# A change to a kernel

A Trainium2 kernel in raw Bass. Each change is traced through the code before it is run; then its result is given, and at the end why.

## The inputs

From the reference program:

~~~python
kernel_name = 'mk_early_fusion_d1_tok_img768_r4_66c0dc'
~~~

The reference program's inputs, by name, type and shape:

~~~text
x: float32 [16, 3, 128, 128]
txt: float32 [16, 32, 192]
L0_tok_conv_w: float32 [192, 3, 16, 16]
L0_tok_conv_b: float32 [192]
L0_tok_wq: float32 [192, 192]
L0_tok_bq: float32 [192]
L0_tok_wk: float32 [192, 192]
L0_tok_bk: float32 [192]
L0_tok_wv: float32 [192, 192]
L0_tok_bv: float32 [192]
L0_tok_wo: float32 [192, 192]
L0_tok_bo: float32 [192]
L0_attn_W_in: float32 [192, 768]
L0_attn_conv_w: float32 [4, 1, 384]
L0_attn_conv_b: float32 [384]
L0_attn_W_x: float32 [384, 80]
L0_attn_W_dt: float32 [48, 384]
L0_attn_b_dt: float32 [384]
L0_attn_A_log: float32 [384, 16]
L0_attn_D_param: float32 [384]
L0_attn_W_out: float32 [384, 192]
L0_ffn_w_in: float32 [1024, 192]
L0_ffn_g_in: float32 [192]
L0_ffn_w_out: float32 [192, 512]
L0_ffn_g_out: float32 [512]
~~~

## The kernel

This version passes the check below. Parts that the changes do not touch are left out, as marked.

~~~python
from contextlib import ExitStack
import math
import concourse.bass as bass
from concourse import mybir
F32 = mybir.dt.float32
BF16 = mybir.dt.bfloat16
ALU = mybir.AluOpType
ACT = mybir.ActivationFunctionType
AX = mybir.AxisListType
NB, NP, NT = 16, 64, 32
L = NP + NT
D = 192
# ... lines 13 to 18 stand in the diff
DI, CT = 384, 3
NS = 16
RANK = 48
HB = NB // 2
HT = HB * L
FH = 512
KW = 4
MAGIC = 12582912.0
LN_EPS, RMS_EPS, Q_EPS = 1e-5, 1e-6, 1e-5
HALF_LN_GUARD = 0.5 * 12.0 * math.log(10.0)
A_LOG_TOP = 80.0
QB = 4
QT = QB * L
NTL = QT // 128
# ... lines 33 to 53 left out
FFN.update(silu=15)
# ... lines 55 to 104 left out
    last, of, before = {}, {}, {}
# ... lines 106 to 109 left out
        before[key] = last[of[key]][2] if of[key] in last else None
        last[of[key]] = (left, i, key)
    return of, before
BANK_OF, BEFORE = banks_of_jobs()
def early_fusion(nc, x_cols, txt, cw, vec96, wq, wk, wv, wo, bo, vec128, w_in, w_xd, w_xbc, w_dt, w_out,
                 f_in, f_out, g_in, g_out, cst, out):
    bc_dram = nc.dram_tensor("bc_rows", (NQ, NS, 2, QT), F32).ap()
    with ExitStack() as ctx:
        def sb(name, shape, dt=F32):
            return ctx.enter_context(nc.sbuf_tensor(name, shape, dt))
        sems = {}
        def sem(name):
# ... lines 122 to 129 stand in the diff
        alog = v128[:, 21:69]
        Aneg = sb("Aneg", [128, NS, CT])
        Ahalf = sb("Ahalf", [128, NS, CT])
        edge = sb("edge", [128, CT])
        guard = sb("guard", [128, 1])
        magic = sb("magic", [128, 2])
        minus_half = sb("minus_half", [128, NTL])
        minus_one = sb("minus_one", [128, NTL])
# ... lines 138 to 144 stand in the diff
        w_out_sb = sb("w_out_sb", [128, CT, D])
        f_in_q = sb("f_in_q", [F, 2, 2 * FH], BF16)
        f_out_q = sb("f_out_q", [128, 4, D], BF16)
        g_in_bc = sb("g_in_bc", [128, D])
        g_out_bc = sb("g_out_bc", [128, FH])
        ones = sb("ones", [128, 128])
        wsum = sb("wsum", [128, 2])
        wmean = sb("wmean", [128, 2])
        wscale = sb("wscale", [128, 2])
        bst = sb("bst", [128, NTL, 6])
        bmv = sb("bmv", [128, NTL, 2])
        warm = sb("warm", [128, 3])
        rstd = sb("rstd", [128, NTL])
        nmr = sb("nmr", [128, NTL])
        h = sb("h", [128, NQ * NTL, D])
        bc = sb("bc", [128, BLOCK, PAIR, 2, QT])
        keep = sb("keep", [128, HALF])
# ... lines 162 to 168 stand in the diff
            if at is not None:
                used[0] = at
            a = used[0]
            used[0] += n
            assert used[0] <= BIG, used[0]
            return big[0:lanes, a:a + n]
        def tile3(n=CT, at=None):
            return carve(n * QT, at=at).rearrange("p (m t) -> p m t", m=n)
        used[0] = SLOTS
        u, delta, later, du, sres = ([None, None] for _ in range(5))
        for s in range(2):
            u[s], delta[s], later[s], du[s], sres[s] = (tile3() for _ in range(5))
        gR = carve(GRING * PW, at=RINGS).rearrange("p (s t) -> p s t", s=GRING)
        vR = carve(VRING * PW).rearrange("p (s t) -> p s t", s=VRING)
        pres = tile3(at=MIX)
        xn = carve(NTL * D).rearrange("p (i c) -> p i c", i=NTL)
        xnT = carve(2 * QT, F).rearrange("p (m t) -> p m t", m=2)
        xdbc = carve(QT, F)
# ... lines 187 to 196 stand in the diff
        prob = carve(2 * 768).rearrange("p (s c) -> p s c", s=2)
        pT = carve(2 * 768, at=REST).rearrange("p (s g q) -> p s g q", s=2, g=6)
        vbd = carve(NB * 6 * 34).rearrange("p (b g c) -> p b g c", b=NB, g=6)
        ao = carve(2 * D).rearrange("p (s c) -> p s c", s=2)
# ... lines 201 to 208 stand in the diff
        yf = carve(NTL * FH).rearrange("p (i c) -> p i c", i=NTL)
        st = carve(NQ * 20 * NTL).rearrange("p (s k i) -> p s k i", s=NQ, k=20)
        dst = carve(NTL * 6).rearrange("p (i c) -> p i c", i=NTL)
        dmv = carve(NQ * NTL * 2).rearrange("p (s i c) -> p s i c", s=NQ, i=NTL)
        qTb = carve(NTL * 128, F).bitcast(BF16).rearrange("p (i m t) -> p i m t", i=NTL, m=2)
        sq = carve(2 * FH // 2).bitcast(BF16).rearrange("p (s c) -> p s c", s=2)
        y2T = carve(NTL * 4 * 128 // 2).bitcast(BF16).rearrange("p (s g t) -> p s g t", s=NTL, g=4)
        def tiles(q, i=slice(0, NTL)):
            return h[:, NTL * q:NTL * (q + 1)][:, i]
        def part(slots, q, m=slice(0, CT)):
            return slots[q % 2][:, m]
        PS = ctx.enter_context(nc.psum_tensor("PS", [128, 8 * 512], F32))
        def bank(i, n=1):
            return PS[:, 512 * i:512 * (i + n)]
        y_sum = bank(0)[:, 0:QT]
        def states(g):
            return bank(1 + 2 * (g % 2), 2)[:, 0:PW]
        def state_of(g, e):
# ... lines 227 to 232 stand in the diff
            return g % BLOCK in VECTOR_C[g // QSTEPS]
        def count(vector, g):
            return sum(on_vector(k) == vector for k in range(g + 1))
        def rows_of(g, s):
            return bc[:, g % BLOCK, :, s, :]
        def pair(ap):
            return ap.rearrange("p (e t) -> p e t", e=PAIR)
        values_out, turned_out = bank(4)[:, 0:HEADS * (HD + 1)], bank(4)[0:F, 256:512]
        project_out = bank(5)[:, 0:2 * D]
        def job_bank(*key):
            return bank(BANK_OF[key])
# ... lines 244 to 256 left out
                engine.wait_ge(sem("c_pool"), count(False, g))
        def delta_of(q, m):
            return m + 1 if q == 0 else CT + q
        LOADS = {"x1": 1, "cw": 1, "v": 4, "qkv": 3, "wo": 1, "txt": 9, "ffn": 2, "mix": 5, "g": 2}
        block = ctx.enter_context(nc.Block())
        @block.sync
        def _(sp):
            def load(name, dst, src):
                sp.dma_start(dst, src).then_inc(sem("ld_" + name), 16)
# ... lines 266 to 272 stand in the diff
            load("qkv", wq_sb, wq)
            load("qkv", wk_sb, wk)
            load("qkv", wv_sb, wv)
            load("wo", wo_sb, wo)
            load("ffn", f_in_raw, f_in.rearrange("p m n -> p (m n)"))
            load("ffn", f_out_raw, f_out.rearrange("p m n -> p (m n)"))
            parts = h[:, :, :].rearrange("p (q i) d -> p q i d", i=NTL)
            text = txt.rearrange("(q b) l d -> b l q d", b=QB)
            for i, rows, n in ((0, 0, 64), (0, 96, 32), (1, 0, 32), (1, 64, 64), (2, 32, 64)):
                load("txt", parts[rows:rows + n, :, i, :], bo.unsqueeze(0).unsqueeze(0).broadcast_to([n, NQ, D]))
            for b, i, rows in ((0, 0, 64), (1, 1, 32), (2, 2, 0), (3, 2, 96)):
                load("txt", parts[rows:rows + NT, :, i, :], text[b])
            load("mix", w_in_sb[:, :, :], w_in)
            sp.wait_ge(sem("w_x_set"), 1)
            load("mix", w_x_sb[:, :, 0:RANK], w_xd)
            load("mix", w_x_sb[:, :, 64:F], w_xbc)
            load("mix", w_dt_sb[:, :], w_dt)
            load("mix", w_out_sb[:, :, :], w_out)
            load("g", g_in_bc[:, :], g_in.partition_broadcast(128))
            load("g", g_out_bc[:, :], g_out.partition_broadcast(128))
            def store(q, j):
                sp.wait_ge(sem("left_f2"), ORDINAL["f2", q, j])
                t = slice(2, 3) if j else slice(0, 2)
                sp.dma_start(out[QB * q:QB * (q + 1)].rearrange("b l d -> (b l) d").rearrange("(i p) d -> p i d", p=128)[:, t],
                             tiles(q, t)).then_inc(sem("out_stored"), 16)
# ... lines 298 to 300 left out
                    sp.wait_ge(sem("s_ps"), PAIRS)
# ... lines 302 to 319 left out
        def _(pool):
            P = nc.gpsimd
# ... lines 322 to 325 left out
                pool.wait_ge(sem("pool_chain"), chain[0])
            link(P.memset(minus_half[:, :], -0.5))
            link(P.memset(minus_one[:, :], -1.0))
            P.memset(w_x_sb[:, :, RANK:64], 0.0).then_inc(sem("w_x_set"), 1)
            link(P.memset(vbd, 0.0))
            link(P.memset(aoT, 0.0))
            link(P.memset(vbd[0:64, :, :, HD:HD + 1], 1.0))
            P.memset(vbd[64:128, :, :, 2 * HD + 1:2 * HD + 2], 1.0).then_inc(sem("vbd_set"), 1)
# ... lines 334 to 347 stand in the diff
                link(P.tensor_tensor(rstd[:, :], rstd[:, :], minus_half[:, :], ALU.pow))
                link(P.tensor_tensor(nmr[:, :], bmv[:, :, 0], rstd[:, :], ALU.mult))
                P.tensor_scalar(nmr[:, :], nmr[:, :], -1.0, 0.0, ALU.mult, ALU.add).then_inc(sem("norm_b"), 1)
            def times_u(q, m=slice(0, CT)):
                job_left(pool, "dt", q, m if q == 0 else CT - 1)
                P.tensor_tensor(part(du, q, m), part(delta, q, m), part(u, q, m), ALU.mult).then_inc(sem("du_ready"), 1)
            def edges(q, m):
                pool.wait_ge(sem("later_ready"), CT * q + m + 1)
                pool.wait_ge(sem("du_ready"), delta_of(q, m))
                pool.wait_ge(sem("edge_ready"), 1)
                P.tensor_tensor(part(delta, q, m).rearrange("p (b l) -> p b l", b=QB)[:, :, 0], ones[:, 0:QB],
                                edge[:, m:m + 1].broadcast_to([128, QB]), ALU.mult).then_inc(sem("edges_in"), 1)
            def times_b(g):
# ... lines 361 to 367 left out
                P.tensor_tensor(pair(vR[:, g % VRING]), part(du, q, m).unsqueeze(1).broadcast_to([128, PAIR, QT]),
                                rows_of(g, 0), ALU.mult).then_inc(sem("v_ready"), 1)
            def times_c(g):
                pool.wait_ge(sem("guarded"), count(False, g))
                v = pair(vR[:, g % VRING])
                P.tensor_tensor(v, v, rows_of(g, 1), ALU.mult).then_inc(sem("c_pool"), 1)
            def root_in(q):
                S = st[:, q]
                pool.wait_ge(sem("var_ready"), q + 1)
                link(P.tensor_scalar(S[:, 2], dmv[:, q, :, 1], 1.0 + RMS_EPS, RMS_EPS * LN_EPS, ALU.mult, ALU.add))
                ins = P.tensor_tensor(S[:, 2], S[:, 2], minus_half[:, :], ALU.pow)
# ... lines 379 to 382 left out
            def center(q):
                if q:
                    job_here(pool, "q1", q - 1, 1)
                P.tensor_tensor(xq, tiles(q), dmv[:, q, :, 0:1].broadcast_to([128, NTL, D]),
                                ALU.subtract).then_inc(sem("centered"), 1)
            def gain_in(q):
                pool.wait_ge(sem("ld_g"), 16 * LOADS["g"])
                pool.wait_ge(sem("centered"), q + 1)
                P.tensor_tensor(xq, xq, g_in_bc[:, :].unsqueeze(1).broadcast_to([128, NTL, D]), ALU.mult
                                ).then_inc(sem("xg_ready"), 1)
            def scale_in(q):
                S = st[:, q]
                pool.wait_ge(sem("max_in"), q + 1)
                link(P.tensor_tensor(S[:, 4], S[:, 3], S[:, 2], ALU.mult))
                link(P.tensor_scalar(S[:, 4], S[:, 4], Q_EPS, 1.0, ALU.max, ALU.mult))
                link(P.tensor_tensor(S[:, 5], S[:, 4], minus_one[:, :], ALU.pow))
                link(P.tensor_tensor(S[:, 6], S[:, 5], S[:, 2], ALU.mult))
                P.tensor_scalar(S[:, 6], S[:, 6], 127.0, 0.0, ALU.mult, ALU.add).then_inc(sem("q1_scale"), 1)
                P.tensor_scalar(S[:, 8], S[:, 4], wmean[:, 0:1], 1.0 / 127.0, ALU.mult, ALU.mult).then_inc(sem("in_scale"), 1)
            def gain_out(q, b):
                pool.wait_ge(sem("sq_done"), NTL * q + b + 1)
                P.tensor_tensor(yf[:, b], yf[:, b], g_out_bc[:, :], ALU.mult).then_inc(sem("yg_ready"), 1)
            def mean_square(q):
                S = st[:, q]
                pool.wait_ge(sem("in_scale"), q + 1)
                link(P.tensor_tensor(S[:, 12], S[:, 8], S[:, 8], ALU.mult))
                pool.wait_ge(sem("sq_done"), NTL * q + NTL)
                link(P.tensor_tensor(S[:, 11], S[:, 12], S[:, 9], ALU.mult))
                link(P.tensor_scalar(S[:, 11], S[:, 11], 1.0 / FH, RMS_EPS, ALU.mult, ALU.add))
                link(P.tensor_tensor(S[:, 11], S[:, 11], minus_half[:, :], ALU.pow))
                ins = P.tensor_tensor(S[:, 12], S[:, 11], S[:, 8], ALU.mult)
# ... lines 414 to 417 left out
            def scale_out(q):
                S = st[:, q]
                pool.wait_ge(sem("max_done"), NTL * (q + 1))
                link(P.tensor_tensor(S[:, 13], S[:, 12], S[:, 10], ALU.mult))
                link(P.tensor_scalar(S[:, 13], S[:, 13], Q_EPS, 1.0, ALU.max, ALU.mult))
                link(P.tensor_tensor(S[:, 14], S[:, 13], minus_one[:, :], ALU.pow))
                link(P.tensor_scalar(S[:, 15], S[:, 14], 127.0, 0.0, ALU.mult, ALU.add))
                P.tensor_tensor(S[:, 15], S[:, 15], S[:, 12], ALU.mult).then_inc(sem("q2_scale"), 1)
                P.tensor_scalar(S[:, 16], S[:, 13], wmean[:, 1:2], 1.0 / 127.0, ALU.mult, ALU.mult
# ... lines 427 to 474 left out
                beside(g)
                if g < STEPS and not on_vector(g):
                    times_c(g)
        @block.tensor
        def _(pe):
            def mm(o_, l_, r_, start, stop):
                return pe.matmul(o_, l_, r_, start=start, stop=stop)
            pe.wait_ge(sem("ld_cw"), 16 * LOADS["cw"])
# ... lines 483 to 535 stand in the diff
                if p:
                    pe.wait_ge(sem("pT_sb"), p)
                for g in range(6):
                    ins = pe.transpose(bank(2, 2)[:, 128 * g:128 * g + 128], prob[:, p % 2, 128 * g:128 * g + 128],
                                       ident)
                ins.then_inc(sem("pT_ps"), 1)
            def values(p):
# ... lines 543 to 549 stand in the diff
                for b2 in range(2):
                    for g in range(6):
                        ins = mm(values_out[64 * b2:64 * b2 + 64, 34 * g:34 * g + 34],
                                 pT[:, p % 2, g, 64 * b2:64 * b2 + 64], vbd[:, 2 * p + b2, g, :], True, True)
                ins.then_inc(sem("o_ps"), 1)
            def turn_out(p):
                pe.wait_ge(sem("ao_ready"), p + 1)
                if p:
                    pe.wait_ge(sem("aoT_sb"), p)
                for m in range(2):
                    ins = pe.transpose(turned_out[:, 128 * m:128 * m + 128], ao[:, p % 2, F * m:F * (m + 1)], ident)
                ins.then_inc(sem("aoT_ps"), 1)
            def project(p):
# ... lines 563 to 568 left out
                for k, i in enumerate((1, 2) if p % 2 else (0,)):
                    for m in range(2):
                        ins = mm(project_out[:, D * k:D * (k + 1)], turned_all[:, m, 128 * i:128 * (i + 1)], wo_sb[:, m, :],
# ... lines 572 to 587 left out
            def turn(q):
                pe.wait_ge(sem("xn_ready"), q + 1)
                for m in range(2):
                    o_ = begin("turn", q, m)
                    for i in range(NTL):
                        ins = pe.transpose(o_[0:F, 128 * i:128 * (i + 1)], xn[:, i, F * m:F * (m + 1)], ident)
                    done(ins, "turn")
            def in_proj(kind, q, j):
# ... lines 596 to 598 left out
                o_ = begin(kind, q, j)
                c = 128 * j + (DI if kind == "z" else 0)
                for m in range(2):
                    ins = mm(o_[:, 0:QT], w_in_sb[:, m, c:c + 128], xnT[:, m, :], m == 0, m == 1)
                done(ins, kind)
            def conv(q, j):
# ... lines 605 to 607 left out
                o_ = begin("cv", q, j)[:, 0:QT].rearrange("p (b l) -> p b l", b=QB)
                xi = pres[:, j].rearrange("p (b l) -> p b l", b=QB)
                pe.matmul(o_, diagW[:, j, KW, :], ones[:, 0:L].unsqueeze(1).broadcast_to([128, QB, L]), start=True, stop=False,
                          skip_group_check=True)
                for s in range(KW):
                    ins = pe.matmul(o_[:, :, s:L], diagW[:, j, KW - 1 - s, :], xi[:, :, 0:L - s], start=False,
                                    stop=s == KW - 1, skip_group_check=True)
                done(ins, "cv")
            def x_proj(q):
# ... lines 617 to 620 left out
                o_ = begin("x", q, 0)
                for m in range(CT):
                    ins = mm(o_[0:F, 0:QT], w_x_sb[:, m, :], part(u, q, m), m == 0, m == CT - 1)
                done(ins, "x")
            def dt_proj(q, m):
                job_left(pe, "x", q, 0)
                o_ = begin("dt", q, m)
                done(mm(o_[:, 0:QT], w_dt_sb[:, 128 * m:128 * m + 128], xd, True, True), "dt")
            def warm_up(n):
                for _ in range(n):
                    mm(bank(0)[:, 0:QT], ident, ident.unsqueeze(1).broadcast_to([128, NTL, 128]), True, True)
            def out_part(q):
                pe.wait_ge(sem("yg_done"), CT * q + CT - 1)
                for j in range(2):
                    o_ = begin("out", q, j)
                    for k, i in enumerate((2,) if j else (0, 1)):
                        for m in range(CT - 1):
                            pe.matmul(o_[:, D * k:D * (k + 1)], part(sres, q, m)[:, 128 * i:128 * (i + 1)],
                                      w_out_sb[:, m, :], start=k == 0 and m == 0, stop=False, skip_group_check=True)
            def out_rest(q, j):
                pe.wait_ge(sem("yg_done"), CT * (q + 1))
                o_ = job_bank("out", q, j)
                for k, i in enumerate((2,) if j else (0, 1)):
                    ins = pe.matmul(o_[:, D * k:D * (k + 1)], part(sres, q, CT - 1)[:, 128 * i:128 * (i + 1)],
                                    w_out_sb[:, CT - 1, :], start=False, stop=True, skip_group_check=True)
                done(ins, "out")
            def out_proj(q, j):
                pe.wait_ge(sem("yg_done"), CT * (q + 1))
                o_ = begin("out", q, j)
                for k, i in enumerate((2,) if j else (0, 1)):
                    for m in range(CT):
                        ins = mm(o_[:, D * k:D * (k + 1)], part(sres, q, m)[:, 128 * i:128 * (i + 1)], w_out_sb[:, m, :],
                                 m == 0, m == CT - 1)
                done(ins, "out")
            def turn_q1(q, j):
# ... lines 656 to 659 left out
                o_ = begin("q1", q, j)[0:F, :].rearrange("p (b m t) -> p b m t", b=2, m=2)
                for k, i in enumerate((2,) if j else (0, 1)):
                    for m in range(2):
                        ins = pe.transpose(o_[:, k, m, :], xq[:, i, F * m:F * (m + 1)], ident)
                done(ins, "q1")
            def ffn_in(kind, q, b):
                job_left(pe, "q1", q, b // 2)
                o_ = begin(kind, q, b)
                c = FH if kind == "gate" else 0
                for m in range(2):
                    ins = mm(o_, qTb[:, b, m, :], f_in_q[:, m, c:c + FH], m == 0, m == 1)
                done(ins, kind)
            def turn_q2(q, b):
# ... lines 673 to 676 left out
                o_ = begin("q2", q, b)
                for g in range(4):
                    ins = pe.transpose(o_[:, 128 * g:128 * (g + 1)], yq[:, b, 128 * g:128 * g + 128], ident)
                done(ins, "q2")
            def ffn_out(q, j):
# ... lines 682 to 687 left out
                o_ = begin("f2", q, j)
                for k, i in enumerate((2,) if j else (0, 1)):
                    for g in range(4):
                        ins = mm(o_[:, D * k:D * (k + 1)], y2T[:, i, g, :], f_out_q[:, g, :], g == 0, g == 3)
                done(ins, "f2")
            def sum_y(g):
                q, m, j = place(g)
                if j == 0:
                    if g:
                        pe.wait_ge(sem("yg_done"), g // BLOCK)
                    pe.matmul(y_sum, diagD[:, m, :], part(u, q, m), start=True, stop=False, skip_group_check=True)
                summed_ready(pe, g)
                for e in range(PAIR):
                    ins = pe.matmul(y_sum, eighth[:, :], vR[:, g % VRING, QT * e:QT * (e + 1)], start=False, stop=True,
                                    skip_group_check=True)
# ... lines 703 to 778 left out
        @block.scalar
        def _(act):
            A = nc.scalar
            act.dma_start(cw_sb, cw).then_inc(sem("ld_cw"), 16)
            act.wait_ge(sem("ld_v"), 16 * LOADS["v"])
            av = Aneg[:, :, :].rearrange("p n m -> p (n m)")
            act.wait_ge(sem("alog_ready"), 1)
            A.activation(av, av, ACT.Exp).then_inc(sem("expA"), 1)
            at = 0
# ... lines 788 to 803 stand in the diff
                    act.wait_ge(sem("qkv_ps"), at + 1)
                    for par in range(2):
                        lanes = slice(64 * par, 64 * par + 64)
# ... lines 807 to 813 stand in the diff
                act.wait_ge(sem("norm_b"), q + 1)
                if q:
                    job_here(act, "turn", q - 1, 1)
                for i in range(NTL):
                    ins = A.activation(xn[:, i, :], tiles(q, i), ACT.Identity, bias=nmr[:, i:i + 1], scale=rstd[:, i:i + 1])
                ins.then_inc(sem("xn_ready"), 1)
            def turned(q):
                for m in range(2):
                    job_here(act, "turn", q, m)
                    A.activation(xnT[:, m, :], job_bank("turn", q, m)[0:F, 0:QT], ACT.Copy).then_inc(sem("left_turn"), 1)
            def first_tap(q, j):
                job_here(act, "xi", q, j)
                A.activation(part(u, q, j), job_bank("xi", q, j)[:, 0:QT], ACT.Identity, bias=convb[:, j:j + 1],
                             scale=convw[:, j, KW - 1:KW]).then_inc(sem("tap_ready"), 1)
            def xi_out(q, j):
# ... lines 829 to 831 left out
                A.activation(pres[:, j, :], job_bank("xi", q, j)[:, 0:QT], ACT.Copy).then_inc(sem("left_xi"), 1)
            def tanh_u(q, j):
# ... lines 834 to 836 left out
                A.activation(part(du, q, j), job_bank("cv", q, j)[:, 0:QT], ACT.Tanh, scale=0.5).then_inc(sem("tu_ready"), 1)
            def tanh_z(q, j):
# ... lines 839 to 841 left out
                A.activation(part(sres, q, j), job_bank("z", q, j)[:, 0:QT], ACT.Tanh, scale=0.5).then_inc(sem("tz_ready"), 1)
            def tanh_first():
                job_left(act, "xi", 0, CT - 1)
                A.activation(part(du, 0), part(u, 0), ACT.Tanh, scale=0.5).then_inc(sem("tu_first"), 1)
            def x_out(q):
# ... lines 847 to 849 left out
                A.activation(xdbc[:, :], job_bank("x", q, 0)[0:F, 0:QT], ACT.Identity, scale=0.5).then_inc(sem("left_x"), 1)
# ... lines 851 to 854 left out
            def softplus(q, m):
                job_here(act, "dt", q, m)
                A.activation(part(delta, q, m), job_bank("dt", q, m)[:, 0:QT], ACT.Softplus, bias=bdt[:, m:m + 1]
                             ).then_inc(sem("left_dt"), 1)
            def decay(g):
# ... lines 860 to 864 left out
                for e in range(PAIR):
                    ins = A.activation(state_of(g, e), part(delta, q, m), ACT.Exp, scale=Aneg[:, PAIR * j + e, m:m + 1])
                ins.then_inc(sem("a_ready"), 1)
            def guards(g):
# ... lines 869 to 872 left out
                for e in range(PAIR):
                    ins = A.activation(
                        gR[:, g % GRING, QT * e:QT * (e + 1)].rearrange("p (b l) -> p b l", b=QB)[:, :, 0:L - 1],
                        lt[:, :, 1:L], ACT.Tanh, bias=guard[:, :], scale=Ahalf[:, PAIR * j + e, m:m + 1])
                ins.then_inc(sem("g_ready"), 1)
            def quant_in(q):
                act.wait_ge(sem("q1_scale"), q + 1)
                for b in range(2 if q == LAST else NTL):
                    ins = A.activation(xq[:, b, :], xq[:, b, :], ACT.Identity, bias=magic[:, 0:1],
# ... lines 882 to 884 left out
            def q1_out(q):
                if q:
                    job_here(act, "up", q - 1, NTL - 1)
                for j in range(2):
                    job_here(act, "q1", q, j)
                    t = slice(2, 3) if j else slice(0, 2)
                    A.activation(qTb[:, t].rearrange("p i m t -> p (i m t)"),
                                 job_bank("q1", q, j)[0:F, 0:256 if j else 512], ACT.Identity, bias=magic[0:F, 1:2]
                                 ).then_inc(sem("left_q1"), 1)
            def silu_gate(q, b):
# ... lines 895 to 899 left out
                A.activation(sg[:, b, :], job_bank("gate", q, b), ACT.Silu, scale=st[:, q, 8, b:b + 1]
                             ).then_inc(sem("left_gate"), 1)
            def square(q, b):
# ... lines 903 to 905 left out
                A.activation(sq[:, b % 2], yf[:, b, :], ACT.Square, accum_out=st[:, q, 9, b:b + 1]
                             ).then_inc(sem("sq_done"), 1)
            def quant_out(q, b):
                act.wait_ge(sem("q2_scale"), q + 1)
                job_left(act, "up", q, NTL - 1)
                A.activation(yq[:, b, :], yf[:, b, :], ACT.Identity, bias=magic[:, 0:1], scale=st[:, q, 15, b:b + 1]
                             ).then_inc(sem("q2_ready"), 1)
            def q2_out(q, b):
# ... lines 914 to 916 left out
                A.activation(y2T[:, b].rearrange("p g t -> p (g t)"), job_bank("q2", q, b), ACT.Identity,
                             bias=magic[:, 1:2]).then_inc(sem("left_q2"), 1)
            def beside(g):
# ... lines 920 to 937 left out
                for q in due("center", g):
                    if q == LAST:
                        A.activation(warm[:, 2:3], v128[:, 0:1], ACT.Silu)
# ... lines 941 to 953 left out
                for half in range(2):
                    for q in due("quant_out%d" % half, g):
                        if q < LAST:
                            quant_out(q, 2 * half)
                            if half == 0:
                                quant_out(q, 1)
                        elif half == 0:
                            quant_out(q, 0)
                for half in range(2):
                    for q in due("q2_out%d" % half, g):
                        if q < LAST:
                            q2_out(q, 2 * half)
                            if half == 0:
                                q2_out(q, 1)
                        elif half == 0:
                            q2_out(q, 0)
            for i in range(PAIRS + 3):
# ... lines 971 to 974 left out
                if i == 8:
                    tanh_first()
                    A.activation(warm[:, 0:1], v128[:, 0:1], ACT.Softplus)
                    x_out(0)
                p = i - 1
                if 0 <= p < PAIRS:
# ... lines 981 to 983 left out
                    A.activation(pT[:, p % 2].rearrange("p g q -> p (g q)"), bank(2, 2)[:, 0:768], ACT.Copy
                                 ).then_inc(sem("pT_sb"), 1)
                p = i
                if p < PAIRS:
                    act.wait_ge(sem("s_read"), p + 1)
                    A.activation(prob[:, p % 2], prob[:, p % 2], ACT.Exp, scale=float(HD) ** -0.5
                                 ).then_inc(sem("p_ready"), 1)
                p = i - 2
                if 0 <= p < PAIRS:
                    act.wait_ge(sem("aoT_ps"), p + 1)
                    if p:
                        act.wait_ge(sem("wo_ps"), p)
                    for m in range(2):
# ... lines 997 to 1003 stand in the diff
                if i == 6:
                    first_tap(0, 0)
                    first_tap(0, 1)
                if i == 8:
                    for m in range(CT):
                        softplus(0, m)
                    A.activation(warm[:, 1:2], v128[:, 0:1], ACT.Exp)
            for g in range(FIRST_STEP, 0):
# ... lines 1012 to 1025 left out
        def _(dve):
# ... lines 1027 to 1042 left out
            for m in range(CT):
                V.tensor_scalar(diagD[:, m, :], ident, dpar[:, m:m + 1], 0.25, ALU.mult, ALU.mult)
            V.tensor_scalar(eighth[:, :], ident, 0.125, None, ALU.mult)
            for m in range(CT):
                for k in range(KW):
                    V.tensor_scalar(diagW[:, m, k, :], ident, convw[:, m, k:k + 1], None, ALU.mult)
                ins = V.tensor_scalar(diagW[:, m, KW, :], ident, convb[:, m:m + 1], None, ALU.mult)
            ins.then_inc(sem("taps_set"), 1)
            dve.wait_ge(sem("ld_ffn"), 16 * LOADS["ffn"])
            V.tensor_reduce(wsum[0:F, 0:1], f_in_raw, AX.X, ALU.add, apply_absolute_value=True)
# ... lines 1053 to 1061 left out
            V.tensor_scalar(wmean[:, 0:1], bank(7)[:, 0:1], 1.0 / (2 * FH * D), Q_EPS, ALU.mult, ALU.max)
            V.tensor_scalar(wmean[:, 1:2], bank(7)[:, 1:2], 1.0 / (FH * D), Q_EPS, ALU.mult, ALU.max
                            ).then_inc(sem("wmean_ready"), 1)
            dve.wait_ge(sem("wmean_ready"), 1)
            link(V.reciprocal(wscale[:, :], wmean[:, :]))
            for raw, n, lanes, i, quantized in ((f_in_raw, 2048, F, 0, f_in_q[:, :, :]), (f_out_raw, 768, 128, 1, f_out_q[:, :, :])):
                tmp = f_tmp[0:lanes, 0:n]
                link(V.tensor_scalar(tmp, raw, wscale[0:lanes, i:i + 1], MAGIC, ALU.mult, ALU.add))
                link(V.tensor_scalar(tmp, tmp, MAGIC, -1.0, ALU.subtract, ALU.max))
# ... lines 1071 to 1085 stand in the diff
                dve.wait_ge(sem("o_ps"), p + 1)
                link(V.reciprocal(rden[:, p % 2, :], ov[:, :, HD]))
                if p >= 2:
                    dve.wait_ge(sem("aoT_ps"), p - 1)
                V.tensor_tensor(ao[:, p % 2].rearrange("p (h d) -> p h d", d=HD), ov[:, :, 0:HD],
                                rden[:, p % 2, :].unsqueeze(2).broadcast_to([128, HEADS, HD]), ALU.mult
                                ).then_inc(sem("ao_ready"), 1)
            def add_bo(p):
                dve.wait_ge(sem("wo_ps"), p + 1)
                if p == 0:
                    dve.wait_ge(sem("ld_txt"), 16 * LOADS["txt"])
                here = tiles(p // 2, slice(1, 3) if p % 2 else slice(0, 1))
                n = 2 if p % 2 else 1
                V.tensor_tensor(here, project_out[:, 0:D * n].rearrange("p (i c) -> p i c", i=n), here, ALU.add
                                ).then_inc(sem("h_sb"), 1)
            def spread_b(q):
# ... lines 1102 to 1104 left out
                for b in range(NTL):
                    ins = V.bn_stats(bst[:, b, :], tiles(q, b))
# ... lines 1107 to 1166 left out
            def add_out(q, j):
                job_here(dve, "out", q, j)
                here = tiles(q, slice(2, 3) if j else slice(0, 2))
                n = 1 if j else 2
                V.tensor_tensor(here, job_bank("out", q, j)[:, 0:D * n].rearrange("p (i c) -> p i c", i=n), here, ALU.add
                                ).then_inc(sem("left_out"), 1)
            def spread(q):
                job_left(dve, "out", q, 1)
                for b in range(NTL):
                    ins = V.bn_stats(dst[:, b, :], tiles(q, b))
                link(ins)
                for b in range(NTL):
                    ins = V.bn_aggr(dmv[:, q, b, :], dst[:, b, :])
                ins.then_inc(sem("var_ready"), 1)
            def center_last(q):
# ... lines 1182 to 1184 left out
                for b in range(NTL):
                    ins = V.scalar_tensor_tensor(xq[:, b, :], tiles(q, b), dmv[:, q, b, 0:1], g_in_bc[:, :],
                                                 ALU.subtract, ALU.mult)
# ... lines 1188 to 1215 left out
            def q2_out_last(q, b):
                job_here(dve, "q2", q, b)
                V.tensor_scalar(y2T[:, b].rearrange("p g t -> p (g t)"), job_bank("q2", q, b), MAGIC, None, ALU.subtract
# ... lines 1219 to 1236 left out
            def finish(q, j):
                job_here(dve, "f2", q, j)
                dve.wait_ge(sem("out_scale"), q + 1)
                for k, i in enumerate((2,) if j else (0, 1)):
                    ins = V.scalar_tensor_tensor(tiles(q, i), job_bank("f2", q, j)[:, D * k:D * (k + 1)],
                                                 st[:, q, 16, i:i + 1], tiles(q, i), ALU.mult, ALU.add)
# ... lines 1243 to 1341 left out
def _lay_out(x, txt, L0_tok_conv_w, L0_tok_conv_b, L0_tok_wq, L0_tok_bq, L0_tok_wk, L0_tok_bk, L0_tok_wv, L0_tok_bv,
# ... lines 1343 to 1345 left out
    import numpy as np
    def tiles(w, k):
        w = np.asarray(w)
        return np.ascontiguousarray(w.reshape(k, w.shape[0] // k, -1).transpose(1, 0, 2))
    def cols(v, k):
        v = np.asarray(v)
        return v.reshape(k, -1).T
    x_cols = np.asarray(x).reshape(16, 3, 8, 16, 8, 16).transpose(1, 3, 5, 0, 2, 4).reshape(6, 128, 2, 512)
    wv_t = np.asarray(L0_tok_wv).T.reshape(192, 6, 2, 16).transpose(0, 2, 1, 3).reshape(192, 192)
    W_x = np.asarray(L0_attn_W_x)
# ... lines 1356 to 1372 stand in the diff
                                  a_log], 1),
        "w_in": tiles(L0_attn_W_in, 2),
        "w_xd": tiles(W_x[:, 0:48], 3),
        "w_xbc": tiles(W_x[:, 48:80], 3),
        "w_dt": np.asarray(L0_attn_W_dt),
        "w_out": tiles(L0_attn_W_out, 3),
        "f_in": tiles(np.asarray(L0_ffn_w_in).T, 2),
        "f_out": tiles(np.asarray(L0_ffn_w_out).T, 4),
        "g_in": np.asarray(L0_ffn_g_in),
        "g_out": np.asarray(L0_ffn_g_out),
        "cst": np.concatenate([eye, 0.5 * eye, heads], 1),
    }
def kernel(**inputs):
# ... lines 1386 to 1391 left out
    for name, a in _lay_out(**inputs).items():
        a = _np.ascontiguousarray(a)
        arrays[f"in_{name}_dram"] = a
        args.append(nc.dram_tensor(f"in_{name}_dram", a.shape, _mybir.dt.from_np(a.dtype), kind="ExternalInput").ap())
    out = nc.dram_tensor("out_0_dram", (16, 96, 192), _mybir.dt.float32, kind="ExternalOutput").ap()
# ... lines 1397 to 1399 left out
~~~

## The check

Each version is built for the chip and then run in the instruction-level simulator with its race detector on. The run must end, and the outputs must be finite and agree with the reference within bounds. A version can fail by a data race, a semaphore race, a deadlock, NaN or inf, wrong values, a read of memory that it has not written, or a refusal by the build. The simulator fills memory that was never written with NaN and refuses most reads of bytes that still belong to an earlier tile.

## Change 1, to the kernel above

~~~diff
--- before.py
+++ after.py
@@ -13,6 +13,9 @@
 F = 96
 HEADS, HD = 12, 16
 HPT = F // HD
+C1 = D - 128
+H0, H1 = 128 // HD, C1 // HD
+QK = D + 128 + 128
 KT = 6
 PAIRS = NB // 2
 GP = 512
@@ -122,8 +125,8 @@
             if name not in sems:
                 sems[name] = ctx.enter_context(nc.semaphore(name))
             return sems[name]
-        CST = sb("cst_sb", [128, 134])
-        ident, headmask = CST[:, 0:128], CST[0:F, 128:134]
+        CST = sb("cst_sb", [128, 128 + HEADS])
+        ident, headmask = CST[:, 0:128], CST[:, 128:128 + HEADS]
         v128 = sb("v128", [128, 69])
         convw = v128[:, 0:12].rearrange("p (m k) -> p m k", k=KW)
         convb, bdt, dpar = v128[:, 12:15], v128[:, 15:18], v128[:, 18:21]
@@ -138,7 +141,7 @@
         eighth = sb("eighth", [128, 128])
         diagD = sb("diagD", [128, CT, 128])
         diagW = sb("diagW", [128, CT, KW + 1, 128])
-        v96 = sb("v96", [F, 8])
+        v96 = sb("v96", [128, 8])
         w_in_sb = sb("w_in_sb", [F, 2, 2 * DI])
         w_x_sb = sb("w_x_sb", [128, CT, F])
         w_dt_sb = sb("w_dt_sb", [RANK, DI])
@@ -162,7 +165,7 @@
         SLOTS, RINGS = 0, 10 * STEP
         MIX = RINGS + (VRING + GRING) * PW
         REST = MIX + STEP + NTL * D + 3 * QT
-        BIG = REST + 7536
+        BIG = REST + 7536 + 128
         big = sb("big", [128, BIG])
         used = [0]
         def carve(n, lanes=128, at=None):
@@ -187,10 +190,10 @@
         xd = xdbc[0:RANK]
         early = bc[:, :].rearrange("p j e s t -> p (j e s t)")
         xs = [early[:, i * KT * GP:(i + 1) * KT * GP].rearrange("p (k t) -> p k t", k=KT) for i in range(2)]
-        qT, kT = (early[0:F, a:a + 2048].rearrange("p (h m t) -> p h m t", h=2, m=2) for a in (6144, 8192))
+        qT, kT = (early[:, a:a + 1536].rearrange("p (s t) -> p s t", s=3) for a in (6144, 8192))
         cw_sb = early[:, 10240:10240 + KT * D].rearrange("p (k n) -> p k n", k=KT)
-        kbd = carve(2 * 2 * HPT * 128, F, at=RINGS).rearrange("p (s m j t) -> p s m j t", s=2, m=2, j=HPT)
-        tT = carve(2048, F).rearrange("p (h m t) -> p h m t", h=2, m=2)
+        kbd = carve(2 * HEADS * 128, at=RINGS).rearrange("p (s j t) -> p s j t", s=2, j=HEADS)
+        tT = carve(1536).rearrange("p (s t) -> p s t", s=3)
         f_tmp = carve(2048)
         f_in_raw = carve(2048, F, at=SLOTS + 5 * STEP)
         f_out_raw = carve(768)
@@ -201,8 +204,8 @@
         aoT = carve(2 * QT, F).rearrange("p (m b l) -> p m b l", m=2, b=QB)
         smax = carve(2 * HEADS).rearrange("p (s c) -> p s c", s=2)
         rden = carve(2 * HEADS).rearrange("p (s c) -> p s c", s=2)
-        wA = carve(4 * 2 * D, F).rearrange("p (w m n) -> p w m n", w=4, m=2)
-        wq_sb, wk_sb, wv_sb, wo_sb = (wA[:, i] for i in range(4))
+        wq_sb, wk_sb, wv_sb = carve(QK), carve(QK), carve(2 * D).rearrange("p (m n) -> p m n", m=2)
+        wo_sb = carve(2 * D, F).rearrange("p (m n) -> p m n", m=2)
         xq = carve(NTL * D, at=REST).rearrange("p (i c) -> p i c", i=NTL)
         sg = carve(NTL * FH).rearrange("p (i c) -> p i c", i=NTL)
         yq = sg
@@ -227,6 +230,8 @@
             return states(g)[:, QT * e:QT * (e + 1)]
         def kept(s):
             return bank(2 + 2 * s)[:, PW - 512:PW - 512 + HALF]
+        def half_lanes(hf):
+            return slice(C1 * hf, C1 * (hf + 1))
         def place(g):
             return g // QSTEPS, g // BLOCK % CT, g % BLOCK
         def on_vector(g):
@@ -266,7 +271,7 @@
             for k in range(0, KT, 2):
                 load("x0_%d" % k, xs[0][:, k:k + 2], x_cols[0][:, k:k + 2])
             load("v", CST[:, 0:128], cst[:, 0:128])
-            load("v", CST[:, 128:134], cst[:, 256:262])
+            load("v", CST[:, 128:128 + HEADS], cst[:, 256:256 + HEADS])
             load("v", v96[:, :], vec96)
             load("v", v128[:, :], vec128)
             load("x1", xs[1], x_cols[1])
@@ -334,14 +339,14 @@
             pool.wait_ge(sem("vbd_set"), 1)
             def block_keys(p):
                 hf, c = p // 4, (p % 4) * 128
-                pool.wait_ge(sem("qkv_sb"), 8 if hf == 0 else 12)
+                pool.wait_ge(sem("qkv_sb"), 6)
                 if p >= 2:
                     pool.wait_ge(sem("s_ps"), p - 1)
-                P.tensor_tensor(
-                    kbd[:, p % 2],
-                    kT[:, hf, :, c:c + 128].unsqueeze(2).broadcast_to([F, 2, HPT, 128]),
-                    headmask.unsqueeze(1).unsqueeze(3).broadcast_to([F, 2, HPT, 128]),
-                    ALU.mult).then_inc(sem("kbd_ready"), 1)
+                for heads, keys in ((slice(0, H0), kT[:, hf]), (slice(H0, HEADS), kT[:, 2])):
+                    k = heads.stop - heads.start
+                    ins = P.tensor_tensor(kbd[:, p % 2, heads], keys[:, c:c + 128].unsqueeze(1).broadcast_to([128, k, 128]),
+                                          headmask[:, heads].unsqueeze(2).broadcast_to([128, k, 128]), ALU.mult)
+                ins.then_inc(sem("kbd_ready"), 1)
             def root(q):
                 pool.wait_ge(sem("var_b"), q + 1)
                 link(P.tensor_scalar(rstd[:, :], bmv[:, :, 1], 1.0, LN_EPS, ALU.mult, ALU.add))
@@ -483,53 +488,56 @@
             for hf in range(2):
                 if hf:
                     pe.wait_ge(sem("ld_x1"), 16)
-                for m in range(2):
-                    for k in range(KT):
-                        if hf == 0 and m == 0 and k % 2 == 0:
-                            pe.wait_ge(sem("ld_x0_%d" % k), 16)
-                        ins = mm(bank(2 * hf + m)[0:F, :], cw_sb[:, k, F * m:F * (m + 1)], xs[hf][:, k, :],
-                                 k == 0, k == KT - 1)
-                    ins.then_inc(sem("qkv_ps"), 1)
+                for k in range(KT):
+                    if hf == 0 and k % 2 == 0:
+                        pe.wait_ge(sem("ld_x0_%d" % k), 16)
+                    ins = mm(bank(hf), cw_sb[:, k, 0:128], xs[hf][:, k, :], k == 0, k == KT - 1)
+                ins.then_inc(sem("qkv_ps"), 1)
+            for k in range(KT):
+                for hf in range(2):
+                    ins = mm(bank(2)[half_lanes(hf), :], cw_sb[:, k, 128:D], xs[hf][:, k, :], k == 0, k == KT - 1)
+            ins.then_inc(sem("qkv_ps"), 1)
             pe.wait_ge(sem("wsum_ready"), 1)
             mm(bank(7)[:, 0:2], ones[:, :], wsum[:, :], True, True).then_inc(sem("wsum_ps"), 1)
             pe.wait_ge(sem("ld_qkv"), 16 * LOADS["qkv"])
-            at = 4
-            for hf in range(2):
-                pe.wait_ge(sem("qkv_sb"), 2 * hf + 2)
-                for w in (wq_sb, wk_sb):
-                    for m in range(2):
-                        if at == 7:
-                            pe.wait_ge(sem("wmean_ready"), 1)
-                        if at >= 8:
-                            pe.wait_ge(sem("qkv_sb"), at - 7)
-                        for k in range(2):
-                            ins = mm(bank(at % 8)[0:F, :], w[:, k, F * m:F * (m + 1)], tT[:, hf, k, :],
-                                     k == 0, k == 1)
-                        ins.then_inc(sem("qkv_ps"), 1)
-                        at += 1
+            for at, w in ((3, wk_sb), (6, wq_sb)):
+                if at == 6:
+                    pe.wait_ge(sem("wmean_ready"), 1)
+                for hf in range(2):
+                    if at == 3:
+                        pe.wait_ge(sem("qkv_sb"), hf + 1)
+                    mm(bank(at + hf), w[:, 0:128], tT[:, hf, :], True, False)
+                pe.wait_ge(sem("qkv_sb"), 3)
+                for hf in range(2):
+                    mm(bank(at + hf), w[half_lanes(hf), D:D + 128], tT[half_lanes(hf), 2, :], False, True
+                       ).then_inc(sem("qkv_ps"), 1)
+                both = bank((at + 2) % 8)
+                for hf in range(2):
+                    pe.matmul(both[half_lanes(hf), :], w[:, 128:D], tT[:, hf, :], start=True, stop=False, skip_group_check=True)
+                pe.matmul(both, w[:, D + 128:QK], tT[:, 2, :], start=False, stop=True, skip_group_check=True
+                          ).then_inc(sem("qkv_ps"), 1)
             def v_tokens(i):
                 hf, s = i // 2, i % 2
                 pe.wait_ge(sem("qkv_sb"), 5 + i)
                 for b4 in range(4):
                     for par in range(2):
-                        for k in range(2):
-                            c = (4 * s + b4) * NP
-                            ins = mm(bank(4 + i)[64 * par:64 * par + 64, F * b4:F * b4 + F],
-                                     tT[:, hf, k, c:c + NP], wv_sb[:, k, F * par:F * (par + 1)],
-                                     k == 0, k == 1)
+                        c = (4 * s + b4) * NP
+                        o_ = bank(4 + i)[64 * par:64 * par + 64, F * b4:F * b4 + F]
+                        mm(o_, tT[:, hf, c:c + NP], wv_sb[:, 0, F * par:F * (par + 1)], True, False)
+                        ins = mm(o_, tT[half_lanes(hf), 2, c:c + NP], wv_sb[half_lanes(hf), 1, F * par:F * (par + 1)], False, True)
                 ins.then_inc(sem("qkv_ps"), 1)
             def scores(p):
                 hf, c = p // 4, (p % 4) * 128
                 if p == 0:
-                    pe.wait_ge(sem("qkv_sb"), 12)
+                    pe.wait_ge(sem("qkv_sb"), 9)
                 pe.wait_ge(sem("kbd_ready"), p + 1)
                 if p:
                     pe.wait_ge(sem("s_read"), p)
                 for b2 in range(2):
-                    for m in range(2):
-                        ins = mm(bank(m)[64 * b2:64 * b2 + 64, 0:HPT * NP],
-                                 qT[:, hf, m, c + 64 * b2:c + 64 * b2 + 64],
-                                 kbd[:, p % 2, m, :, 64 * b2:64 * b2 + 64], True, True)
+                    t = slice(64 * b2, 64 * b2 + 64)
+                    mm(bank(0)[t, 0:H0 * NP], qT[:, hf, c:c + 128][:, t], kbd[:, p % 2, 0:H0, t], True, True)
+                    ins = mm(bank(1)[t, 0:H1 * NP], qT[half_lanes(hf), 2, c:c + 128][:, t],
+                             kbd[half_lanes(hf), p % 2, H0:HEADS, t], True, True)
                 ins.then_inc(sem("s_ps"), 1)
             def turn_prob(p):
                 pe.wait_ge(sem("p_ready"), p + 1)
@@ -543,7 +551,7 @@
                 pe.wait_ge(sem("pT_sb"), p + 1)
                 if p == 0:
                     pe.wait_ge(sem("vbd_set"), 1)
-                    pe.wait_ge(sem("qkv_sb"), 16)
+                    pe.wait_ge(sem("qkv_sb"), 13)
                 if p:
                     pe.wait_ge(sem("ao_ready"), p)
                     pe.wait_ge(sem("aoT_sb"), p)
@@ -788,16 +796,11 @@
             def evac(dst, bias):
                 nonlocal at
                 act.wait_ge(sem("qkv_ps"), at + 1)
-                A.activation(dst, bank(at % 8)[0:F, :], ACT.Identity, bias=bias).then_inc(sem("qkv_sb"), 1)
+                A.activation(dst, bank(at % 8), ACT.Identity, bias=bias).then_inc(sem("qkv_sb"), 1)
                 at += 1
-            for hf in range(2):
-                for m in range(2):
-                    evac(tT[:, hf, m, :], v96[:, m:m + 1])
-            for hf in range(2):
-                for m in range(2):
-                    evac(qT[:, hf, m, :], v96[:, 2 + m:3 + m])
-                for m in range(2):
-                    evac(kT[:, hf, m, :], v96[:, 4 + m:5 + m])
+            for dst, col in ((tT, 0), (kT, 4), (qT, 2)):
+                for s in range(3):
+                    evac(dst[:, s, :], v96[:, col + s // 2:col + s // 2 + 1])
             act.wait_ge(sem("vbd_set"), 1)
             for hf in range(2):
                 for s in range(2):
@@ -807,7 +810,7 @@
                         b0 = 8 * hf + 4 * s
                         ins = A.activation(
                             vbd[lanes, b0:b0 + 4, :, 17 * par:17 * par + HD],
-                            bank(at % 8)[lanes, 0:4 * F].rearrange("p (b g c) -> p b g c", b=4, g=6), ACT.Copy)
+                            bank(4 + 2 * hf + s)[lanes, 0:4 * F].rearrange("p (b g c) -> p b g c", b=4, g=6), ACT.Copy)
                     ins.then_inc(sem("qkv_sb"), 1)
                     at += 1
             def normed(q):
@@ -997,7 +1000,7 @@
                         b = 2 * (p % 2)
                         ins = A.activation(aoT[:, m, b:b + 2, 0:NP],
                                            turned_out[:, 128 * m:128 * m + 128].rearrange("p (b l) -> p b l", b=2), ACT.Identity,
-                                           bias=v96[:, 6 + m:7 + m])
+                                           bias=v96[0:F, 6 + m:7 + m])
                     ins.then_inc(sem("aoT_sb"), 1)
                 if i == 5:
                     turned(0)
@@ -1071,15 +1074,14 @@
                 link(V.tensor_scalar(quantized.rearrange("p m n -> p (m n)"), tmp, 1.0, None, ALU.min))
             dve.wait_ge(sem("ld_wo"), 16 * LOADS["wo"])
             def softmax_in(p):
-                sc = bank(0, 2)[:, :].rearrange("p (m c) -> p m c", m=2)[:, :, 0:HPT * NP].rearrange(
-                    "p m (j t) -> p m j t", j=HPT)
-                mx = smax[:, p % 2, :].rearrange("p (m j) -> p m j", m=2)
+                sc = bank(0, 2)[:, 0:HEADS * NP].rearrange("p (j t) -> p j t", j=HEADS)
+                mx = smax[:, p % 2, :]
                 dve.wait_ge(sem("s_ps"), p + 1)
                 link(V.tensor_reduce(mx, sc, AX.X, ALU.max))
                 if p >= 2:
                     dve.wait_ge(sem("pT_ps"), p - 1)
-                V.tensor_tensor(prob[:, p % 2].rearrange("p (m j t) -> p m j t", m=2, j=HPT), sc,
-                                mx.unsqueeze(3).broadcast_to([128, 2, HPT, NP]), ALU.subtract
+                V.tensor_tensor(prob[:, p % 2].rearrange("p (j t) -> p j t", j=HEADS), sc,
+                                mx.unsqueeze(2).broadcast_to([128, HEADS, NP]), ALU.subtract
                                 ).then_inc(sem("s_read"), 1)
             def softmax_out(p):
                 ov = values_out.rearrange("p (h c) -> p h c", c=HD + 1)
@@ -1356,17 +1358,31 @@
     conv_w = np.asarray(L0_attn_conv_w).reshape(4, 3, 128).transpose(2, 1, 0).reshape(128, 12)
     a_log = np.asarray(L0_attn_A_log).reshape(3, 128, 16).transpose(1, 2, 0).reshape(128, 48)
     eye = np.eye(128, dtype=np.float32)
-    heads = np.zeros((128, 6), np.float32)
-    for j in range(6):
+    heads = np.zeros((128, 12), np.float32)
+    for j in range(8):
         heads[16 * j:16 * j + 16, j] = 1.0
+    for j in range(4):
+        for half in (0, 64):
+            heads[half + 16 * j:half + 16 * j + 16, 8 + j] = 1.0
+    def twice(w):
+        return np.concatenate([w, w], 0)
+    def by_halves(w):
+        corner = np.zeros((128, 128), w.dtype)
+        corner[0:64, 0:64] = corner[64:128, 64:128] = w[128:192, 128:192]
+        return np.concatenate([w[0:128], twice(w[128:192, 0:128]), corner], 1)
+    def lanes(v):
+        v = np.asarray(v)
+        return np.stack([v[0:128], twice(v[128:192])], 1)
+    bv = np.zeros((128, 2), np.float32)
+    bv[0:96] = cols(L0_tok_bv, 2)
     return {
         "x_cols": np.ascontiguousarray(x_cols.transpose(2, 1, 0, 3)),
         "txt": np.asarray(txt),
         "cw": tiles(np.asarray(L0_tok_conv_w).reshape(192, 768).T, 6),
-        "vec96": np.concatenate([cols(L0_tok_conv_b, 2), cols(L0_tok_bq, 2), cols(L0_tok_bk, 2), cols(L0_tok_bv, 2)], 1),
-        "wq": tiles(np.asarray(L0_tok_wq).T, 2),
-        "wk": tiles(np.asarray(L0_tok_wk).T, 2),
-        "wv": tiles(wv_t, 2),
+        "vec96": np.concatenate([lanes(L0_tok_conv_b), lanes(L0_tok_bq), lanes(L0_tok_bk), bv], 1),
+        "wq": by_halves(np.asarray(L0_tok_wq).T),
+        "wk": by_halves(np.asarray(L0_tok_wk).T),
+        "wv": np.stack([wv_t[0:128], twice(wv_t[128:192])], 1),
         "wo": tiles(np.asarray(L0_tok_wo).T, 2),
         "bo": np.asarray(L0_tok_bo),
         "vec128": np.concatenate([conv_w, cols(L0_attn_conv_b, 3), cols(L0_attn_b_dt, 3), cols(L0_attn_D_param, 3),
~~~

### Trace

1. The hunks in order.
 - Constants: C1=64, H0=8, H1=4, QK=192+128+128=448.
 - CST grows from 134 to 140 columns, headmask becomes 128 lanes × 12, and v96 gets 128 lanes.
 - BIG grows by 128 floats.
 - qT, kT, tT become [128,3,512]; kbd becomes [128,2,12,128]; wq/wk become [128,448], wv [128,2,192], wo [96,2,192].
 - `half_lanes(hf)` is new; the headmask load changes.
 - `block_keys` waits `qkv_sb` 6 and issues two multiplies.
 - Tensor engine: the convolution uses banks 0–2, keys 3–5, queries 6, 7, 0. `v_tokens` and `scores` are rewritten; `values` waits 13.
 - `evac` order becomes tT, kT, qT; the value evacuation names its bank.
 - The aoT bias is cut to F lanes; `softmax_in` reads one run of 768; host layouts change.

2. Does the carving fit? From REST: pT 1536, vbd 16·6·34=3264, ao 384, aoT 768, smax 24, rden 24, together 6000. Then 448+448+384+384=1664 gives 7664. BIG is REST+7536+128=REST+7664, so the assert holds with equality. From RINGS: kbd 2·12·128=3072 as before, tT 1536 against 2048, f_tmp 2048. The end moves down by 512, so nothing reaches further into MIX. SBUF growth is 512+24 bytes per partition; the total cannot be formed from the printed lines.

3. Does the shifted f_tmp meet a ring slot too early? It is written by the Vector engine before `softmax_in(0)`. The scan follows through `s_read`, the exponential and `s_ps`, so later ring writes follow those increments. The xq/sg/yf overlay ends at REST+5594 (576+1536+1536+240+18+24+384+512+768), short of the weights at REST+6000. Closed.

4. The `early` views: xs cover 0–6144, qT 6144–7680, kT 8192–9728, cw from 10240. They are disjoint. The later overwrite of bc has a printed wait, `sp.wait_ge(sem("s_ps"), PAIRS)`, after the last score.

5. Convolution. hf=0 waits each `ld_x0_k`, hf=1 waits `ld_x1`, so the third loop has both inputs. Bank 0 gets channels 0–127 of half 0, bank 1 those of half 1. Bank 2 gets channels 128–191, half 0 on partitions 0–63 and half 1 on 64–127. Do the two interleaved groups in bank 2 clear each other's bits? The Trainium skill's PSUM page says a first matmul clears the bank only over the quadrants it writes: quadrants 0–1 for one, 2–3 for the other. No clash in the memory. These go through `mm` without `skip_group_check`; whether the group check tracks groups by partition is not shown, a small residual risk.

6. `qkv_ps` counts: 1, 2, 3 for the convolution; 4, 5, 6 for keys; 7, 8, 9 for queries; 10–13 for values. `evac` with at=0..8 waits at+1 and reads `bank(at % 8)`: 0,1,2,3,4,5,6,7,0. The producers write 0,1,2, then 3,4,5, then 6,7 and `(6+2)%8`=0. They agree.

7. Keys: hf=0 waits `qkv_sb` 1 for tT[:,0], hf=1 waits 2 for tT[:,1], then 3 for tT[:,2]. The second matmul takes w rows 64hf..64hf+63 of columns 192:320, which `by_halves` fills with w[128:192, 0:128] twice. Its moving operand is tT[half_lanes(hf),2], channels 128–191 of that half. Both operands start at partition 64hf, and the sum is right.
 The `both` bank: w[:,128:192] against tT[:,hf] starts each partition half, then the block-diagonal corner adds the rest. All bits were set by the two starts, so the third matmul accumulates on all 128 partitions.

8. Could row tiles collide in one bank? The K=64 matmuls on rows 0–63 and 64–127 go to banks at and at+1, which differ. In `v_tokens` hf is constant within a call, so its K=64 matmuls into bank 4+i share one row tile; the next par writes other quadrants. In `scores`, hf is constant within a pair, and p=3 to p=4 is separated by `s_read`. Closed.

9. Bank reuse. Bank 0 for queries: `qkv_sb`≥3 has been waited, and evacuation 0 is count 1. Bank 7 held the weight sums: `wmean_ready` is awaited before at=6, after the Vector engine's reads of bank 7. That engine's printed needs up to there are loads and wsum, not queries, so no cycle appears. `v_tokens(i)` uses bank 4+i, evacuated at count 5+i, exactly what it waits. The evacuation reads `bank(4 + 2 * hf + s)`, the same bank.

10. Counts downstream: kT is complete at 3+3=6, which `block_keys` waits. qT is complete at 9, which `scores(0)` waits, and that also frees bank 0. Values end at 13, which `values(0)` waits, freeing bank 4. A leftover `qkv_sb` wait above 13 would hang, but none is printed outside the diff.

11. `block_keys` increments only on the second multiply. Can the first still be running? The Trainium skill's GPSIMD page says each core begins instruction N+1 after its share of N, and completion needs all eight cores. The slices 0:8 and 8:12 do not overlap and neither reads the other, so the increment covers both. Slot reuse at p≥2 waits `s_ps` p−1, i.e. scores(p−2). The mask arrives under `ld_v`, awaited by the Scalar engine before it increments `qkv_sb`.

12. Scores: heads 0–7, K=128, N=8·64=512, exactly one bank. Heads 8–11, K=64 at partition 64hf, N=256 in bank 1. The mask columns 8+j are set at rows 16j and 64+16j, so lanes of the half in use are masked properly. p=0, 3, 4, 7: hf is 0,0,1,1 and c is 0,384,0,384, inside 512. `bank(0, 2)[:, 0:768]` is then head-major, 12×64, the same head order as the old (m j). prob keeps its 768 layout, so `turn_prob` is undisturbed.

13. Values: wv rows 0–127 in slot 0, 128–191 twice in slot 1. K=128 then K=64 at 64hf, start then accumulate, each group closed before the next start in those quadrants. Finished columns keep their data, since only bits are cleared.

14. Biases: `col + s // 2` gives col, col, col+1; `lanes` puts v[0:128] in the first and v[128:192] twice in the second. Order is conv 0–1, q 2–3, k 4–5, v 6–7, matching `((tT, 0), (kT, 4), (qT, 2))`. bv occupies rows 0–95 and is read as `v96[0:F, 6+m]`, on the lanes of `turned_out`. cst is 128+128+12 wide and 256:268 is loaded. Load counts stay 4 and 3.

15. Never-written lanes: tT, kT, qT, kbd and both weight matrices are filled on all 128 lanes; the corner's zeros multiply finite data.

16. No fault was found. The riskiest new access is the accumulation onto `both` and bank 2 by partition halves, closed by the per-quadrant clearing and by `start=False` on the corner matmul after both starts. Residual risk is the group check and unseen waits on `qkv_sb`. The forecast is a pass.

Verdict before the run: it passes the check (chance of passing: 85 in 100).

### Result

The version passed the check.

## Why change 1 passed

A near version failed with a data race:

~~~text
RaceCondition: Serialization hazard (Pool instruction with Q7 core 4 reading SBUF partitions 64-79 then Pool instruction with Q7 core 0 reading SBUF partitions 64-79): the earlier instruction is Pool instruction #21 and engine Pool is only synchronized with Pool instructions through #18 when the current instruction issues; two Q7 cores both reading, or both writing, the same 16 SBUF partitions at the same time can corrupt data and hang the Pool engine (seen on trn2 hardware). Make the Pool engine wait for the earlier instruction's completion before it issues the current one.
Earlier instruction:
[cut]
~~~

From that version to this one:

~~~diff
--- before.py
+++ after.py
@@ -343,9 +343,8 @@
                 if p >= 2:
                     pool.wait_ge(sem("s_ps"), p - 1)
-                for lanes, heads, keys in ((slice(0, 128), slice(0, H0), kT[:, hf]),
-                                           (half_lanes(hf), slice(H0, HEADS), kT[half_lanes(hf), 2])):
-                    n, k = lanes.stop - lanes.start, heads.stop - heads.start
-                    ins = P.tensor_tensor(kbd[lanes, p % 2, heads], keys[:, c:c + 128].unsqueeze(1).broadcast_to([n, k, 128]),
-                                          headmask[lanes, heads].unsqueeze(2).broadcast_to([n, k, 128]), ALU.mult)
+                for heads, keys in ((slice(0, H0), kT[:, hf]), (slice(H0, HEADS), kT[:, 2])):
+                    k = heads.stop - heads.start
+                    ins = P.tensor_tensor(kbd[:, p % 2, heads], keys[:, c:c + 128].unsqueeze(1).broadcast_to([128, k, 128]),
+                                          headmask[:, heads].unsqueeze(2).broadcast_to([128, k, 128]), ALU.mult)
                 ins.then_inc(sem("kbd_ready"), 1)
             def root(q):
~~~

The easiest break is `block_keys`, where two Pool multiplies are issued with no wait between them. In the passing version both take operands such as `kbd[:, p % 2, heads]` and `headmask[:, heads]` on all 128 lanes. Every operand starts at partition 0, so each Q7 core meets only its own 16 partitions in both instructions, in its own order.

The near version gave the second multiply `half_lanes(hf)`. For `hf` = 1 that starts at partition 64. The cores are counted from the start partition, so core 0 then reads 64-79 while core 4 may still be reading 64-79 for the first multiply. That is the message's pair of cores and its range.

The pair is likely the two multiplies of p = 4, the first with `hf` = 1. There `pool.wait_ge(sem("s_ps"), p - 1)` waits for scores(2), which waited for the keys of p = 2. If #18 is the second multiply of p = 2, p = 3 takes two more and #21 is the first multiply of p = 4. For `hf` = 0 the half starts at partition 0, so the cores agree.

The deciding rule, that two cores both reading, or both writing, the same 16 partitions need a wait, comes from the message. The extra lanes hold finite products that `kbd[half_lanes(hf), p % 2, H0:HEADS, t]` does not read.

On a chip. No chip run of this version is shown, and a pass in the simulator leaves that open.

The trace in hindsight. The forecast was right. Steps 6, 9 and 10 carried it: banks 0 to 7 then 0, and `qkv_sb` thresholds 6, 9 and 13, recount correctly.

Step 11 reached the right place but closed it on "The slices 0:8 and 8:12 do not overlap". The case is decided by partitions per core, and the closing fact, both multiplies starting at partition 0, was not stated. Step 16 named the PSUM accumulation as riskiest instead.

Step 3 rested partly on scan lines left out. The result settles, for the checker, the open doubts of steps 5 and 10: the group check on bank 2 and unseen `qkv_sb` waits.

To carry over. When one Pool multiply is split into back-to-back instructions over different lane ranges, count the Q7 cores from each operand's start partition. Without a wait or an explicit drain between them, 16 partitions that both instructions read, or both write, must fall to the same core in both; disjoint output columns are not enough.
